# A change to a kernel

A Trainium2 kernel in raw Bass. Each change is traced through the code before it is run; then its result is given, and at the end why.

## The inputs

From the reference program:

~~~python
kernel_name = 'mk_xattn_seq_d2_seqx_r8_ad8e8a'
~~~

The reference program's inputs, by name, type and shape:

~~~text
x: float32 [16, 128, 128]
ctx_1024: float32 [16, 128, 128]
mask_Bx1x1xS2_if1: int32 [16, 1, 1, 128]
mask_Bx1xSxS2_if1: int32 [16, 1, 128, 128]
L0_xattn_sa_wq: float32 [128, 128]
L0_xattn_sa_bq: float32 [128]
L0_xattn_sa_wk: float32 [128, 128]
L0_xattn_sa_bk: float32 [128]
L0_xattn_sa_wv: float32 [128, 128]
L0_xattn_sa_bv: float32 [128]
L0_xattn_sa_wo: float32 [128, 128]
L0_xattn_sa_bo: float32 [128]
L0_xattn_ca_wq: float32 [128, 128]
L0_xattn_ca_bq: float32 [128]
L0_xattn_ca_wk: float32 [128, 128]
L0_xattn_ca_bk: float32 [128]
L0_xattn_ca_wv: float32 [128, 128]
L0_xattn_ca_bv: float32 [128]
L0_xattn_ca_wo: float32 [128, 128]
L0_xattn_ca_bo: float32 [128]
L0_xattn_ffn_w1: float32 [512, 128]
L0_xattn_ffn_b1: float32 [512]
L0_xattn_ffn_w2: float32 [128, 512]
L0_xattn_ffn_b2: float32 [128]
L0_xattn_ln1_g: float32 [128]
L0_xattn_ln1_b: float32 [128]
L0_xattn_ln2_g: float32 [128]
L0_xattn_ln2_b: float32 [128]
L0_xattn_ln3_g: float32 [128]
L0_xattn_ln3_b: float32 [128]
L1_xattn_Wq: float32 [128, 128]
L1_xattn_bq: float32 [128]
L1_xattn_Wk: float32 [128, 128]
L1_xattn_bk: float32 [128]
L1_xattn_Wv: float32 [128, 128]
L1_xattn_bv: float32 [128]
L1_xattn_Wo: float32 [128, 128]
L1_xattn_bo: float32 [128]
L1_xattn_ln_gamma: float32 [128]
L1_xattn_ln_beta: float32 [128]
~~~

## The kernel

This version passes the check below. Parts that the changes do not touch are left out, as marked.

~~~python
import concourse.bass as bass
from concourse import mybir
from contextlib import ExitStack
F32 = mybir.dt.float32
BF16 = mybir.dt.bfloat16
I32 = mybir.dt.int32
U32 = mybir.dt.uint32
ALU = mybir.AluOpType
ACT = mybir.ActivationFunctionType
AX = mybir.AxisListType
B, S, D, H, DK, FF = 16, 128, 128, 16, 8, 512
PAIRS = H // 2
LAYERS = 3
GB = 4
GT = GB * S
NG = B // GB
UNITS, GROUPS = LAYERS * B, LAYERS * NG
CH = H // 4
NPROD = 6
Q_PART = [0, 0, 0, 1, 1, 2]
K_PART = [0, 1, 2, 0, 1, 0]
MASK_ROW = 16 * NPROD
MAX_ROW = MASK_ROW + 1
K_SCORES = MAX_ROW
SCALE = float(1.0 / DK ** 0.5)
NEG = -float(2 ** 30)
EPS = 1e-5
STACKS = 3
PROBS = 6
LEAD = 3
WQ, WK, WV, WO, W1, W2 = 0, 3 * D, 6 * D, 9 * D, 12 * D, 12 * D + FF
WCOLS = W2 + FF
VBQ, VBK, VBV, VB1, VG, VB = 0, 3, 6, 9, 13, 16
VCOLS = 19
R_BOSA, R_G, R_B, R_BO = 0, 1, 5, 9
ROWS = 12
BK_S, BK_ST, BK_PV, BK_X, BK_G, BK_Y = 0, 2, 4, 5, 6, 7
def schedule():
    tasks = []
    for g in range(GROUPS):
        s = 4 * g
        tasks += [(s - 8, 2, "K", g), (s - 8, 3, "V", g), (s - 7, 3, "Q", g)]
        if g < NG:
            tasks += [(s - 7, 1, "A", g)]
        else:
            tasks += [(s - 7, 2, "X", g)]
        if g >= 2 * NG:
            tasks += [(s - 9, 0, "FX", g), (s - 9, 1, "H0", g), (s - 9, 2, "H1", g), (s - 9, 3, "H2", g),
                      (s - 8, 0, "H3", g), (s - 8, 1, "F2", g)]
    return sorted(tasks)
def build(nc, x_tok, x_t, ctx_t, mask_k, mask_qk, weights, vectors, rows, k_rows, q_rows, ident_in, out):
    tasks = schedule()
    index = {(kind, g): n for n, (_, _, kind, g) in enumerate(tasks)}
    at = {(slot, step): (kind, g) for slot, step, kind, g in tasks}
# ... lines 55 to 57 left out
    with ctx:
        def sb(name, shape, dt=F32):
            return ctx.enter_context(nc.sbuf_tensor(name, shape, dt))
        def sem(name):
            return ctx.enter_context(nc.semaphore(name))
        w = sb("w", [128, WCOLS])
        vec = sb("vec", [128, VCOLS])
        row = sb("row", [128, ROWS, D])
        ident = sb("ident", [128, 128])
        identb = sb("identb", [128, 128], BF16)
        xt = sb("xt", [128, B * S])
        ct = sb("ct", [128, B * S])
        res = sb("res", [128, B, D])
# ... lines 71 to 81 left out
        qst = [sb(f"qst{n}", [128, PAIRS, GT], BF16) for n in range(STACKS)]
        kst = [sb(f"kst{n}", [128, PAIRS, 2, GT], BF16) for n in range(STACKS)]
# ... lines 84 to 90 left out
        anyk = sb("anyk", [128, B], BF16)
        anyf = sb("anyf", [128, B])
        mqk = sb("mqk", [128, B, S], BF16)
        mk = sb("mk", [128, B, S], BF16)
        zrow = sb("zrow", [1, GT], BF16)
# ... lines 96 to 102 left out
        onT = sb("onT", [128, S])
        fin = sb("fin", [128, 2, GB, D])
        ps = ctx.enter_context(nc.psum_tensor("ps", [128, 8, 512], F32))
        mqk_in = norm[:, :, :].bitcast(I32)
        mk_in = hid[:, :, :].bitcast(I32).rearrange("p a (b k) -> p (a b) k", k=S)
        ld_w, ld_vec, ld_row, ld_id = sem("ld_w"), sem("ld_vec"), sem("ld_row"), sem("ld_id")
        ld_x, ld_c, ld_res, ld_mqk, ld_mk = sem("ld_x"), sem("ld_c"), sem("ld_res"), sem("ld_mqk"), sem("ld_mk")
        zeroed = [sem(f"zeroed{n}") for n in range(STACKS)]
        ld_rows = [sem(f"ld_rows{n}") for n in range(STACKS)]
        stacked = [sem(f"stacked{n}") for n in range(STACKS)]
        ident_ready, const_ready, masks_ready = sem("ident_ready"), sem("const_ready"), sem("masks_ready")
        mask_step, bias_rows = sem("mask_step"), sem("bias_rows")
        g_ready, g_evac = sem("g_ready"), sem("g_evac")
        s_ready, max_done = sem("s_ready"), sem("max_done")
        nparts_step, nparts_done, mt_ready, mt_evac = sem("nparts_step"), sem("nparts_done"), sem("mt_ready"), sem("mt_evac")
# ... lines 118 to 123 left out
        vareps_done, rstd_done, norm_done, gain_done, res_done = (
            sem("vareps_done"), sem("rstd_done"), sem("norm_done"), sem("gain_done"), sem("res_done"))
        p1 = {m: sem(f"part1_{m}") for m in "QK"}
        r1 = {m: sem(f"rest_{m}") for m in "QK"}
        p2 = {m: sem(f"part2_{m}") for m in "QK"}
        p3 = {m: sem(f"part3_{m}") for m in "QK"}
        fin_ready, stored = sem("fin_ready"), [sem("stored0"), sem("stored1")]
        def dmas_before(g):
            return sum(18 + (1 if mask_dma(o) else 0) for o in range(g % STACKS, g, STACKS))
        def mask_dma(g):
            return NG <= g < 2 * NG or 2 * NG <= g < 2 * NG + STACKS
        def all_stacked(g):
            return 16 * (dmas_before(g) + 18 + (1 if mask_dma(g) else 0))
        def norm_index(layer, g):
            return norm_order.index((layer, g))
# ... lines 139 to 146 left out
        for layer, g in norm_order:
# ... lines 148 to 150 left out
        block = ctx.enter_context(nc.Block())
        @block.sync
        def _(sp):
            sp.dma_start(xt[:, :], x_t).then_inc(ld_x, 16)
            sp.dma_start(w[:, :], weights).then_inc(ld_w, 16)
            sp.dma_start(vec[:, :], vectors).then_inc(ld_vec, 16)
            sp.dma_start(ident[:, :], ident_in).then_inc(ld_id, 16)
            sp.dma_start(mqk_in, mask_qk.rearrange("b q k -> q b k")).then_inc(ld_mqk, 16)
            for n in range(STACKS):
                sp.wait_ge(zeroed[n], 2)
                sp.dma_start(kst[n][MASK_ROW:128, :, :, :], k_rows).then_inc(ld_rows[n], 16)
                sp.dma_start(qst[n][MASK_ROW:128, :, :], q_rows).then_inc(ld_rows[n], 16)
                if n == 0:
                    sp.dma_start(res[:, :, :], x_tok.rearrange("b t d -> t b d")).then_inc(ld_res, 16)
                    sp.dma_start(row[:, :, :], rows.partition_broadcast(128)).then_inc(ld_row, 16)
                if n == 1:
                    sp.dma_start(ct[:, :], ctx_t).then_inc(ld_c, 16)
                    sp.dma_start(mk_in, mask_k.partition_broadcast(128)).then_inc(ld_mk, 16)
            def stack_free(g):
                if g >= STACKS:
                    sp.wait_ge(st_ready, 4 * CH * (g - STACKS + 1))
                else:
                    sp.wait_ge(ld_rows[g], 32)
            def stack_k(g, c):
                for a in range(2):
                    sp.dma_start(kst[g % STACKS][16 * c + 8 * a:16 * c + 8 * a + 8, :, a, :],
                                 part["K"][64 * a:64 * a + 64, K_PART[c], :]).then_inc(stacked[g % STACKS], 16)
            def stack_q(g, c):
                sp.dma_start(qst[g % STACKS][16 * c:16 * c + 16, :, :],
                             part["Q"][:, Q_PART[c], :]).then_inc(stacked[g % STACKS], 16)
            for s, i in steps:
                if i == 3 and 0 <= s + 2 < UNITS:
                    u = s + 2
                    g, b = u // 4, u % 4
                    sp.wait_ge(mt_evac, u + 1)
                    sp.dma_start(qst[g % STACKS][MAX_ROW:MAX_ROW + 6, :, b * S:(b + 1) * S],
                                 mt[:, u % 2, :]).then_inc(max_loaded[u % 2], 16)
                if (s + 7) % 4 == 0 and i == 3 or (s + 6) % 4 == 0 and i < 3:
                    g, n = ((s + 7) // 4, 0) if i == 3 else ((s + 6) // 4, i + 1)
                    if 0 <= g < GROUPS and n < 3:
                        if n == 0:
                            stack_free(g)
                            sp.wait_ge(p3["K"], g + 1)
                            if mask_dma(g):
                                src = zrow[0:1, :]
                                if g < 2 * NG:
                                    sp.wait_ge(bias_rows, 1)
                                    src = mk[0:1, :, :].rearrange("p b k -> p (b k)")[:, (g % NG) * GT:(g % NG + 1) * GT]
                                sp.dma_start(kst[g % STACKS][MASK_ROW:MASK_ROW + 1, :, :, :].rearrange("o p a t -> o (p a) t"),
                                             src.unsqueeze(1).to_broadcast([1, 2 * PAIRS, GT])).then_inc(stacked[g % STACKS], 16)
                        stack_k(g, 2 * n)
                        stack_k(g, 2 * n + 1)
                if (s + 5) % 4 == 0 and i < 3:
                    g = (s + 5) // 4
                    if 0 <= g < GROUPS:
                        if i == 0:
                            sp.wait_ge(p3["Q"], g + 1)
                        stack_q(g, 2 * i)
                        stack_q(g, 2 * i + 1)
                if i == 3 and 0 <= s - 3 and s - 3 < UNITS and s - 3 >= 2 * B and (s - 3) % 4 == 3:
                    g = (s - 3 - 2 * B) // 4
                    sp.wait_ge(fin_ready, g + 1)
                    sp.dma_start(out[GB * g:GB * g + GB].rearrange("b t d -> t b d"),
                                 fin[:, g % 2, :, :]).then_inc(stored[g % 2], 16)
            sp.wait_ge(stored[0], 16 * (NG // 2))
            sp.wait_ge(stored[1], 16 * (NG // 2))
        @block.tensor
        def _(pe):
            mm = nc.tensor.matmul
            def scores(u, i):
                g, b, n = u // 4, u % 4, CH * u + i
                q, k, tok = qst[g % STACKS], kst[g % STACKS], slice(b * S, (b + 1) * S)
                if b == 0 and i == 0:
                    pe.wait_ge(stacked[g % STACKS], all_stacked(g))
                    if g < STACKS:
                        pe.wait_ge(ld_rows[g], 32)
                if n >= 2:
                    pe.wait_ge(max_done, n - 1)
                bank = ps[:, BK_S + n % 2, :]
                masked = u < B
                if masked:
                    if n == 0:
                        pe.wait_ge(masks_ready, 1)
                        pe.wait_ge(ident_ready, 1)
                    mm(bank.rearrange("p (h k) -> p h k", h=4), identb[:, :],
                       mqk[:, u, :].unsqueeze(1).to_broadcast([128, 4, S]), start=True, stop=False, skip_group_check=True)
                for j in range(2):
                    p = 2 * i + j
                    last = mm(bank[:, 256 * j:256 * j + 256].rearrange("p (a k) -> p a k", a=2), q[0:K_SCORES, p, tok],
                              k[0:K_SCORES, p, :, tok], start=not masked, stop=True, skip_group_check=True)
                last.then_inc(s_ready, 1)
            def shifted_scores(u, i):
                g, b, n = u // 4, u % 4, CH * u + i
# ... lines 244 to 252 left out
                       identb[:, :].unsqueeze(1).to_broadcast([128, 4, S]), start=True, stop=False, skip_group_check=True)
                for c in range(4):
                    p, a = 2 * i + c // 2, c % 2
                    last = mm(bank[:, c * S:(c + 1) * S], k[:, p, a, tok], q[:, p, tok],
                              start=not masked, stop=True, skip_group_check=True)
                last.then_inc(st_ready, 1)
            def values(n):
                u, i = n // CH, n % CH
                g, b = u // 4, u % 4
                pe.wait_ge(exp_done, n + 1)
                if i == 0:
                    if b == 0:
                        pe.wait_ge(g_evac, index["V", g] + 1)
                    if u > 0:
                        pe.wait_ge(o9_evac, u)
                    else:
                        pe.wait_ge(const_ready, 1)
                for c in range(4):
                    last = mm(ps[32 * c:32 * c + 32, BK_PV, i * S:(i + 1) * S], vst[g % STACKS][:, b, 4 * i + c, :],
                              probs[:, n % PROBS, c, :], start=True, stop=True, tile_position=(0, 32 * c))
                last.then_inc(pv_done, 1)
            def transposed_rows(source_rows, g, n):
                pe.wait_ge(norm_done, n + 1)
                for b in range(GB):
                    last = nc.tensor.transpose(ps[:, BK_G, b * S:(b + 1) * S], source_rows[:, GB * (g % NG) + b, :], ident[:, :])
                return last
            def group_task(kind, g):
                layer, gg = g // NG, g % NG
                n = index[kind, g]
                if n > 0:
                    pe.wait_ge(g_evac, n)
                bank = ps[:, BK_G, :]
                ctxs = xt if layer == 0 else ct
                tok = slice(gg * GT, (gg + 1) * GT)
                if kind in "KV" and g == NG:
                    pe.wait_ge(ld_c, 16)
                if kind == "A":
                    pe.wait_ge(mask_step, 2)
                    pe.wait_ge(ident_ready, 1)
                    for b in range(GB):
                        last = mm(bank[:, b * S:(b + 1) * S], anyk[:, GB * gg + b:GB * gg + b + 1].to_broadcast([128, 128]),
                                  identb[:, :], start=True, stop=True)
                elif kind == "K":
                    if g == 0:
                        pe.wait_ge(ld_w, 16)
                        pe.wait_ge(ld_x, 16)
                    last = mm(bank, w[:, WK + layer * D:WK + (layer + 1) * D], ctxs[:, tok], start=True, stop=True)
                elif kind == "V":
                    for b in range(GB):
                        last = mm(bank[:, b * D:(b + 1) * D], ctxs[:, (GB * gg + b) * S:(GB * gg + b + 1) * S],
                                  w[:, WV + layer * D:WV + (layer + 1) * D], start=True, stop=True)
                elif kind == "Q":
                    if layer > 0:
                        pe.wait_ge(g_evac, index["X", g] + 1)
                    src = xt[:, tok] if layer == 0 else xg[:, :]
                    last = mm(bank, w[:, WQ + layer * D:WQ + (layer + 1) * D], src, start=True, stop=True)
                elif kind == "X":
                    last = transposed_rows(norm, g, norm_index(source[layer], gg))
                elif kind == "FX":
                    last = transposed_rows(norm, g, norm_index(1, gg))
                elif kind[0] == "H":
                    j = int(kind[1])
                    pe.wait_ge(g_evac, index["FX", g] + 1)
                    last = mm(bank, w[:, W1 + j * 128:W1 + (j + 1) * 128], xg[:, :], start=True, stop=True)
                else:
                    pe.wait_ge(g_evac, index["H3", g] + 1)
                    for b in range(GB):
                        for j in range(4):
                            last = mm(bank[:, b * D:(b + 1) * D], hid[:, j, b * S:(b + 1) * S],
                                      w[:, W2 + j * D:W2 + (j + 1) * D], start=j == 0, stop=j == 3)
                last.then_inc(g_ready, 1)
            for s, i in steps:
                if 0 <= s + LEAD < UNITS:
# ... lines 326 to 328 left out
                n = CH * s + i - 2
                if 0 <= n < CH * UNITS:
                    values(n)
                if i == 2 and 0 <= s + 2 < UNITS:
                    u = s + 2
                    pe.wait_ge(nparts_done, u + 1)
                    if u > 3:
# ... lines 336 to 338 left out
                    if u == 0:
                        pe.wait_ge(ident_ready, 1)
                    nc.tensor.transpose(ps[0:48, BK_X, 0:S // 2].bitcast(BF16), nparts[:, u % 2, :, :].rearrange("p n h -> p (n h)"),
                                        identb[:, :]).then_inc(mt_ready, 1)
                if i == 3 and 0 <= s - 1 < UNITS:
                    u = s - 1
                    pe.wait_ge(o9_evac, u + 1)
                    pe.wait_ge(mt_evac, min(u + 4, UNITS))
                    if u == 0:
                        pe.wait_ge(ld_id, 16)
                    for j in range(CH):
                        last = nc.tensor.transpose(ps[:, BK_X, j * S:(j + 1) * S], o9[:, j, :], ident[:, :])
                    last.then_inc(ox_ready, 1)
                if i == 1 and 0 <= s - 2 < UNITS:
                    u = s - 2
                    pe.wait_ge(onorm_done, u + 1)
                    if u > 0:
                        pe.wait_ge(resid_done, u)
                    nc.tensor.transpose(ps[:, BK_Y, 0:S], onorm[:, :], ident[:, :]).then_inc(ot_ready, 1)
                if i == 3 and 0 <= s - 2 < UNITS:
                    u = s - 2
                    layer = u // B
                    pe.wait_ge(ot_evac, u + 1)
                    mm(ps[:, BK_Y, S:2 * S], onT[:, :], w[:, WO + layer * D:WO + (layer + 1) * D],
                       start=True, stop=True).then_inc(wo_ready, 1)
                if (s, i) in at:
                    group_task(*at[s, i])
        @block.scalar
        def _(act):
            def evacuate(kind, g):
                layer, gg, n = g // NG, g % NG, index[kind, g]
                bank = ps[:, BK_G, :]
                if kind in ("Q", "F2"):
                    return
                act.wait_ge(g_ready, n + 1)
                if kind == "A":
                    if g > 0:
                        act.wait_ge(g_evac, index["Q", g - 1] + 1)
                    i_ = nc.scalar.activation(qscale[:, :], bank, ACT.Copy, scale=SCALE)
                elif kind == "K":
                    if g == 0:
                        act.wait_ge(ld_vec, 16)
                    else:
                        act.wait_ge(r1["K"], g)
                    i_ = nc.scalar.activation(full["K"][:, :], bank, ACT.Identity, bias=vec[:, VBK + layer:VBK + layer + 1])
                elif kind == "V":
                    if g >= STACKS:
                        act.wait_ge(pv_done, 4 * CH * (g - STACKS + 1))
                    if g == 0:
                        act.wait_ge(const_ready, 1)
                    i_ = nc.scalar.activation(vst[g % STACKS][:, :, :, 0:DK].rearrange("p b h d -> p (b h) d"),
                                              bank.rearrange("p (n d) -> p n d", d=DK), ACT.Copy)
                elif kind in ("X", "FX"):
                    m = 1 if kind == "FX" else (0 if layer == 1 else 2)
                    i_ = nc.scalar.activation(xg[:, :], bank, ACT.Identity, scale=vec[:, VG + m:VG + m + 1],
                                              bias=vec[:, VB + m:VB + m + 1])
                else:
                    j = int(kind[1])
                    i_ = nc.scalar.activation(hid[:, j, :], bank, ACT.Relu, bias=vec[:, VB1 + j:VB1 + j + 1])
                i_.then_inc(g_evac, 1)
            for s, i in steps:
# ... lines 400 to 405 left out
                if 0 <= s < UNITS:
# ... lines 407 to 410 left out
                    nc.scalar.activation(probs[:, n % PROBS, :, :].rearrange("p h q -> p (h q)"),
                                         ps[:, BK_ST + n % 2, :], ACT.Exp).then_inc(exp_done, 1)
                if (s, i) in at:
                    evacuate(*at[s, i])
                if i == 2 and 0 <= s + 2 < UNITS:
                    u = s + 2
                    act.wait_ge(mt_ready, u + 1)
                    if u >= 2:
                        act.wait_ge(max_loaded[u % 2], 16 * (u // 2))
                    nc.scalar.activation(mt[:, u % 2, :], ps[0:48, BK_X, 0:S // 2].bitcast(BF16), ACT.Copy).then_inc(mt_evac, 1)
                if i == 2 and 0 <= s - 2 < UNITS:
                    u = s - 2
# ... lines 423 to 428 left out
        def _(dve):
            v = nc.vector
            v.memset(kst[0][:, :, :, :].rearrange("p n a t -> p (n a t)").bitcast(U32), 0).then_inc(zeroed[0], 1)
            v.memset(qst[0][:, :, :].rearrange("p n t -> p (n t)").bitcast(U32), 0).then_inc(zeroed[0], 1)
            dve.wait_ge(ld_id, 16)
            v.tensor_copy(identb[:, :], ident[:, :]).then_inc(ident_ready, 1)
            dve.wait_ge(ld_mqk, 16)
            v.tensor_scalar(mqk[:, :, :], mqk_in, 0.0, NEG, ALU.is_equal, ALU.mult).then_inc(masks_ready, 1)
            dve.wait_ge(masks_ready, 1)
            v.tensor_reduce(anyf[:, :], mqk[:, :, :], AX.X, ALU.max).then_inc(mask_step, 1)
            dve.wait_ge(mask_step, 1)
            v.tensor_scalar(anyk[:, :], anyf[:, :], 0.0, None, ALU.is_ge).then_inc(mask_step, 1)
            def key_mask():
                dve.wait_ge(ld_mk, 16)
                v.tensor_scalar(mk[:, :, :], mk_in, 0.0, NEG, ALU.is_equal, ALU.mult).then_inc(bias_rows, 1)
                dve.wait_ge(bias_rows, 1)
                dve.wait_ge(mask_step, 2)
                v.tensor_reduce(anyf[:, :], mk[:, :, :], AX.X, ALU.max).then_inc(mask_step, 1)
                dve.wait_ge(mask_step, 3)
                v.tensor_scalar(cscale[:, :], anyf[:, :], 0.0, SCALE, ALU.is_ge, ALU.mult).then_inc(mask_step, 1)
            def normalize(n, sums, stats, group):
                dve.wait_ge(rstd_done, n + 1)
                for b in range(GB):
                    last = v.tensor_scalar(norm[:, GB * group + b, :], sums[:, b, :], stats[:, b, 0:1],
                                           rstd[:, n % 2, b:b + 1], ALU.subtract, ALU.mult)
                last.then_inc(norm_done, 1)
            def first_part(m, g):
                if m == "K":
                    dve.wait_ge(g_evac, index["K", g] + 1)
                else:
                    dve.wait_ge(g_evac, index["Q", g] + 1)
                if g > 0:
                    dve.wait_ge(stacked[(g - 1) % STACKS], all_stacked(g - 1))
                v.tensor_copy(part[m][:, 0, :], full[m][:, :]).then_inc(p1[m], 1)
            def second_part(m, g):
                dve.wait_ge(r1[m], g + 1)
                v.tensor_copy(part[m][:, 1, :], rest[m][:, :]).then_inc(p2[m], 1)
            for s, i in steps:
# ... lines 467 to 500 left out
                if i == 2 and 0 <= s - 3 < UNITS and (s - 3) % 4 == 3:
                    u = s - 3
                    layer, gg = u // B, (u // 4) % NG
                    dve.wait_ge(mv_done, u + 1)
                    if layer == 0 and gg == 0:
                        dve.wait_ge(masks_ready, 1)
                    if layer > 0:
                        before = ("F" if layer == 2 else layer - 1, gg)
                        dve.wait_ge(gain_done, norm_order.index(before) + 2)
                    normalize(norm_index(layer, gg), rsum[:, 0, :, :], mv, gg)
                kind, g = at.get((s, i), ("", 0))
                if kind == "Q":
# ... lines 513 to 518 left out
                    if g == 0:
                        dve.wait_ge(ld_vec, 16)
                    if layer == 0:
                        dve.wait_ge(g_evac, index["A", g] + 1)
                        i_ = v.scalar_tensor_tensor(full["Q"][:, :], bank, bias, qscale[:, :], ALU.add, ALU.mult)
                    elif layer == 1:
                        if g == NG:
                            dve.wait_ge(mask_step, 4)
                        i_ = v.scalar_tensor_tensor(
                            full["Q"][:, :].rearrange("p (b t) -> p b t", b=GB), bank.rearrange("p (b t) -> p b t", b=GB), bias,
                            cscale[:, GB * (g % NG):GB * (g % NG) + GB].unsqueeze(2).to_broadcast([128, GB, S]), ALU.add, ALU.mult)
                    else:
                        i_ = v.tensor_scalar(full["Q"][:, :], bank, bias, SCALE, ALU.add, ALU.mult)
# ... lines 532 to 546 left out
                if i == 0 and at.get((s - 1, 1), ("", 0))[0] == "F2":
                    g = at[s - 1, 1][1]
                    dve.wait_ge(gain_done, norm_index(1, g % NG) + 2)
                    dve.wait_ge(fmv_done, g - 2 * NG + 1)
                    normalize(norm_index("F", g % NG), rsum[:, 1, :, :], fmv, g % NG)
                for m, slot, step, do in (("K", 7, 0, first_part), ("K", 7, 2, second_part),
                                          ("Q", 6, 1, first_part), ("Q", 6, 3, second_part)):
                    if i == step and (s + slot) % 4 == 0 and 0 <= (s + slot) // 4 < GROUPS:
                        do(m, (s + slot) // 4)
                if s == -1 and i == 0:
                    key_mask()
        @block.gpsimd
        def _(pool):
            gp = nc.gpsimd
            for n in range(STACKS):
                last = gp.memset(vst[n][:, :, :, DK:32].rearrange("p b h d -> p (b h) d"), 1.0)
                if n == 0:
                    gp.memset(mhalf[:, :], -0.5)
                    gp.memset(zrow[:, :], 0.0)
                if n > 0:
                    gp.memset(kst[n][:, :, :, :].rearrange("p n a t -> p (n a t)").bitcast(U32), 0).then_inc(zeroed[n], 1)
                    gp.memset(qst[n][:, :, :].rearrange("p n t -> p (n t)").bitcast(U32), 0).then_inc(zeroed[n], 1)
            last.then_inc(const_ready, 1)
            def gain_row(j):
                return row[:, R_G + j, :].unsqueeze(1).to_broadcast([128, GB, D])
            def offset_row(j):
                return row[:, R_B + j, :].unsqueeze(1).to_broadcast([128, GB, D])
            pool.wait_ge(ld_row, 16)
            for j in range(3):
                last = gp.tensor_tensor(row[:, R_B + j, :], row[:, R_B + j, :], row[:, R_BO + j, :], ALU.add)
            last.then_inc(gain_done, 1)
            pool.wait_ge(ld_res, 16)
            for g in range(NG):
                gp.tensor_tensor(res[:, GB * g:GB * g + GB, :], res[:, GB * g:GB * g + GB, :],
                                 row[:, R_BOSA, :].unsqueeze(1).to_broadcast([128, GB, D]), ALU.add).then_inc(res_done, 1)
            def deviation(n, stats):
                if n > 1:
                    pool.wait_ge(norm_done, n - 1)
                gp.tensor_scalar(vareps[:, n % 2, :].unsqueeze(2), stats[:, :, 1:2], EPS, None, ALU.add).then_inc(vareps_done, 1)
                pool.wait_ge(vareps_done, n + 1)
                gp.tensor_tensor(rstd[:, n % 2, :], vareps[:, n % 2, :], mhalf[:, :], ALU.pow).then_inc(rstd_done, 1)
            def affine(n, layer, gg):
                j = {0: 0, 1: 1, "F": 2, 2: 3}[layer]
                pool.wait_ge(norm_done, n + 1)
                if layer == 2:
                    dst = fin[:, gg % 2, :, :]
                    if gg >= 2:
                        pool.wait_ge(stored[gg % 2], 16 * (gg // 2))
                else:
                    dst = res[:, GB * gg:GB * gg + GB, :]
                gp.tensor_tensor(dst, norm[:, GB * gg:GB * gg + GB, :], gain_row(j), ALU.mult).then_inc(gain_done, 1)
                pool.wait_ge(gain_done, n + 2)
                gp.tensor_tensor(dst, dst, offset_row(j), ALU.add).then_inc(fin_ready if layer == 2 else res_done, 1)
            for s, i in steps:
# ... lines 601 to 619 left out
                if i == 2 and at.get((s, 1), ("", 0))[0] == "F2":
                    g = at[s, 1][1]
                    pool.wait_ge(fmv_done, g - 2 * NG + 1)
                    deviation(norm_index("F", g % NG), fmv)
                if i == 2 and 0 <= s - 3 < UNITS and (s - 3) % 4 == 3:
                    u = s - 3
                    affine(norm_index(u // B, (u // 4) % NG), u // B, (u // 4) % NG)
                if i == 0 and at.get((s - 1, 1), ("", 0))[0] == "F2":
                    g = at[s - 1, 1][1]
                    affine(norm_index("F", g % NG), "F", g % NG)
                for m, slot, step in (("K", 7, 0), ("Q", 6, 1)):
                    if i == step and (s + slot) % 4 == 0 and 0 <= (s + slot) // 4 < GROUPS:
                        g = (s + slot) // 4
                        pool.wait_ge(p1[m], g + 1)
                        if g > 0:
                            pool.wait_ge(p2[m], g)
                            pool.wait_ge(p3[m], g)
                        gp.tensor_tensor(rest[m][:, :], full[m][:, :], part[m][:, 0, :], ALU.subtract).then_inc(r1[m], 1)
                for m, slot, step in (("K", 7, 2), ("Q", 6, 3)):
                    if i == step and (s + slot) % 4 == 0 and 0 <= (s + slot) // 4 < GROUPS:
# ... lines 640 to 642 left out
def kernel(**inputs):
# ... lines 644 to 648 left out
    a = {k: _np.asarray(v) for k, v in inputs.items()}
    def to_rows(wt):
        return wt.reshape(PAIRS, 2, DK, D).transpose(3, 1, 2, 0).reshape(D, D)
    def to_col(bias):
        return bias.reshape(PAIRS, 2, DK).transpose(1, 2, 0).reshape(D, 1)
    att = [("L0_xattn_sa_w", "L0_xattn_sa_b"), ("L0_xattn_ca_w", "L0_xattn_ca_b"), ("L1_xattn_W", "L1_xattn_b")]
    weights = _np.concatenate(
        [to_rows(a[wn + "q"]) for wn, _ in att] + [to_rows(a[wn + "k"]) for wn, _ in att]
        + [a[wn + "v"].T for wn, _ in att] + [a[wn + "o"].T for wn, _ in att]
        + [a["L0_xattn_ffn_w1"].T]
        + [a["L0_xattn_ffn_w2"].T.reshape(4, 128, D).transpose(1, 0, 2).reshape(128, FF)], axis=1)
    vectors = _np.concatenate(
# ... lines 661 to 665 left out
    rows = _np.stack(
        [a["L0_xattn_sa_bo"]] + [a[f"L0_xattn_ln{n}_g"] for n in (1, 2, 3)] + [a["L1_xattn_ln_gamma"]]
        + [a[f"L0_xattn_ln{n}_b"] for n in (1, 2, 3)] + [a["L1_xattn_ln_beta"]]
        + [a["L0_xattn_ca_bo"], a["L0_xattn_ffn_b2"], a["L1_xattn_bo"]])
    k_rows = _np.zeros((32, PAIRS, 2, GT), _ml.bfloat16)
    for n in range(3):
        for h in range(2):
            k_rows[1 + 2 * n + h, :, h, :] = 1
    q_rows = _np.zeros((32, PAIRS, GT), _ml.bfloat16)
    q_rows[0] = 1
    arrays = {
        "x_tok": a["x"], "x_t": a["x"].transpose(2, 0, 1).reshape(D, B * S),
        "ctx_t": a["ctx_1024"].transpose(2, 0, 1).reshape(D, B * S),
        "mask_k": a["mask_Bx1x1xS2_if1"].reshape(B, S), "mask_qk": a["mask_Bx1xSxS2_if1"].reshape(B, S, S),
        "weights": weights, "vectors": vectors, "rows": rows, "k_rows": k_rows, "q_rows": q_rows,
        "ident": _np.eye(128, dtype=_np.float32),
    }
    arrays = {k: _np.ascontiguousarray(v) for k, v in arrays.items()}
    nc = _bacc.Bacc("TRN2", target_bir_lowering=False, num_devices=1)
    args = [nc.dram_tensor("in_" + k, v.shape, _mybir.dt.from_np(v.dtype), kind="ExternalInput").ap() for k, v in arrays.items()]
    args.append(nc.dram_tensor("out_0", (B, S, D), _mybir.dt.float32, kind="ExternalOutput").ap())
# ... lines 687 to 690 left out
~~~

## The check

Each version is built for the chip and then run in the instruction-level simulator with its race detector on. The run must end, and the outputs must be finite and agree with the reference within bounds. A version can fail by a data race, a semaphore race, a deadlock, NaN or inf, wrong values, a read of memory that it has not written, or a refusal by the build. The simulator fills memory that was never written with NaN and refuses most reads of bytes that still belong to an earlier tile.

## Change 1, to the kernel above

~~~diff
--- before.py
+++ after.py
@@ -22,13 +22,15 @@
 MASK_ROW = 16 * NPROD
 MAX_ROW = MASK_ROW + 1
 K_SCORES = MAX_ROW
+K_SHIFTED = MAX_ROW + 6
 SCALE = float(1.0 / DK ** 0.5)
 NEG = -float(2 ** 30)
 EPS = 1e-5
 STACKS = 3
 PROBS = 6
 LEAD = 3
-WQ, WK, WV, WO, W1, W2 = 0, 3 * D, 6 * D, 9 * D, 12 * D, 12 * D + FF
+WQ, WK, WV, WO, WL = 0, D, 2 * D, 3 * D, 4 * D
+W1, W2 = LAYERS * WL, LAYERS * WL + FF
 WCOLS = W2 + FF
 VBQ, VBK, VBV, VB1, VG, VB = 0, 3, 6, 9, 13, 16
 VCOLS = 19
@@ -48,7 +50,7 @@
             tasks += [(s - 9, 0, "FX", g), (s - 9, 1, "H0", g), (s - 9, 2, "H1", g), (s - 9, 3, "H2", g),
                       (s - 8, 0, "H3", g), (s - 8, 1, "F2", g)]
     return sorted(tasks)
-def build(nc, x_tok, x_t, ctx_t, mask_k, mask_qk, weights, vectors, rows, k_rows, q_rows, ident_in, out):
+def build(nc, x_tok, x_t, ctx_t, mask_k, mask_qk, weights, vectors, rows, k_rows, ident_in, out):
     tasks = schedule()
     index = {(kind, g): n for n, (_, _, kind, g) in enumerate(tasks)}
     at = {(slot, step): (kind, g) for slot, step, kind, g in tasks}
@@ -106,12 +108,14 @@
         mqk_in = norm[:, :, :].bitcast(I32)
         mk_in = hid[:, :, :].bitcast(I32).rearrange("p a (b k) -> p (a b) k", k=S)
         ld_w, ld_vec, ld_row, ld_id = sem("ld_w"), sem("ld_vec"), sem("ld_row"), sem("ld_id")
-        ld_x, ld_c, ld_res, ld_mqk, ld_mk = sem("ld_x"), sem("ld_c"), sem("ld_res"), sem("ld_mqk"), sem("ld_mk")
+        ld_x, ld_c, ld_res, ld_mk = sem("ld_x"), sem("ld_c"), sem("ld_res"), sem("ld_mk")
+        ld_mqk = [sem(f"ld_mqk{g}") for g in range(NG)]
         zeroed = [sem(f"zeroed{n}") for n in range(STACKS)]
+        q_ones = [sem(f"q_ones{n}") for n in range(STACKS)]
         ld_rows = [sem(f"ld_rows{n}") for n in range(STACKS)]
         stacked = [sem(f"stacked{n}") for n in range(STACKS)]
         ident_ready, const_ready, masks_ready = sem("ident_ready"), sem("const_ready"), sem("masks_ready")
-        mask_step, bias_rows = sem("mask_step"), sem("bias_rows")
+        mask_step, flags_ready, bias_rows = sem("mask_step"), sem("flags_ready"), sem("bias_rows")
         g_ready, g_evac = sem("g_ready"), sem("g_evac")
         s_ready, max_done = sem("s_ready"), sem("max_done")
         nparts_step, nparts_done, mt_ready, mt_evac = sem("nparts_step"), sem("nparts_done"), sem("mt_ready"), sem("mt_evac")
@@ -151,26 +155,35 @@
         block = ctx.enter_context(nc.Block())
         @block.sync
         def _(sp):
-            sp.dma_start(xt[:, :], x_t).then_inc(ld_x, 16)
-            sp.dma_start(w[:, :], weights).then_inc(ld_w, 16)
+            sp.dma_start(w[:, 0:WL], weights[:, 0:WL]).then_inc(ld_w, 16)
+            sp.dma_start(xt[:, 0:GT], x_t[:, 0:GT]).then_inc(ld_x, 16)
             sp.dma_start(vec[:, :], vectors).then_inc(ld_vec, 16)
             sp.dma_start(ident[:, :], ident_in).then_inc(ld_id, 16)
-            sp.dma_start(mqk_in, mask_qk.rearrange("b q k -> q b k")).then_inc(ld_mqk, 16)
-            for n in range(STACKS):
-                sp.wait_ge(zeroed[n], 2)
-                sp.dma_start(kst[n][MASK_ROW:128, :, :, :], k_rows).then_inc(ld_rows[n], 16)
-                sp.dma_start(qst[n][MASK_ROW:128, :, :], q_rows).then_inc(ld_rows[n], 16)
-                if n == 0:
-                    sp.dma_start(res[:, :, :], x_tok.rearrange("b t d -> t b d")).then_inc(ld_res, 16)
-                    sp.dma_start(row[:, :, :], rows.partition_broadcast(128)).then_inc(ld_row, 16)
-                if n == 1:
-                    sp.dma_start(ct[:, :], ctx_t).then_inc(ld_c, 16)
-                    sp.dma_start(mk_in, mask_k.partition_broadcast(128)).then_inc(ld_mk, 16)
+            def query_mask(g):
+                sp.dma_start(mqk_in[:, GB * g:GB * g + GB, :], mask_qk[GB * g:GB * g + GB].rearrange("b q k -> q b k"))\
+                    .then_inc(ld_mqk[g], 16)
+            def max_rows(n):
+                sp.wait_ge(zeroed[n], 1)
+                sp.dma_start(kst[n][MAX_ROW:K_SHIFTED, :, :, :], k_rows).then_inc(ld_rows[n], 16)
+            query_mask(0)
+            max_rows(0)
+            sp.dma_start(xt[:, GT:B * S], x_t[:, GT:B * S]).then_inc(ld_x, 16)
+            query_mask(1)
+            def later_loads():
+                sp.dma_start(row[:, :, :], rows.partition_broadcast(128)).then_inc(ld_row, 16)
+                sp.dma_start(res[:, :, :], x_tok.rearrange("b t d -> t b d")).then_inc(ld_res, 16)
+                for n in range(1, STACKS):
+                    max_rows(n)
+                query_mask(2)
+                query_mask(3)
+                sp.dma_start(ct[:, :], ctx_t).then_inc(ld_c, 16)
+                sp.dma_start(mk_in, mask_k.partition_broadcast(128)).then_inc(ld_mk, 16)
+                sp.dma_start(w[:, WL:WCOLS], weights[:, WL:WCOLS]).then_inc(ld_w, 16)
             def stack_free(g):
                 if g >= STACKS:
                     sp.wait_ge(st_ready, 4 * CH * (g - STACKS + 1))
                 else:
-                    sp.wait_ge(ld_rows[g], 32)
+                    sp.wait_ge(ld_rows[g], 16)
             def stack_k(g, c):
                 for a in range(2):
                     sp.dma_start(kst[g % STACKS][16 * c + 8 * a:16 * c + 8 * a + 8, :, a, :],
@@ -185,28 +198,33 @@
                     sp.wait_ge(mt_evac, u + 1)
                     sp.dma_start(qst[g % STACKS][MAX_ROW:MAX_ROW + 6, :, b * S:(b + 1) * S],
                                  mt[:, u % 2, :]).then_inc(max_loaded[u % 2], 16)
-                if (s + 7) % 4 == 0 and i == 3 or (s + 6) % 4 == 0 and i < 3:
-                    g, n = ((s + 7) // 4, 0) if i == 3 else ((s + 6) // 4, i + 1)
-                    if 0 <= g < GROUPS and n < 3:
+                for n, slot, step in ((0, 7, 1), (1, 7, 3), (2, 6, 1)):
+                    g = (s + slot) // 4
+                    if i == step and (s + slot) % 4 == 0 and 0 <= g < GROUPS:
                         if n == 0:
                             stack_free(g)
-                            sp.wait_ge(p3["K"], g + 1)
-                            if mask_dma(g):
-                                src = zrow[0:1, :]
-                                if g < 2 * NG:
-                                    sp.wait_ge(bias_rows, 1)
-                                    src = mk[0:1, :, :].rearrange("p b k -> p (b k)")[:, (g % NG) * GT:(g % NG + 1) * GT]
-                                sp.dma_start(kst[g % STACKS][MASK_ROW:MASK_ROW + 1, :, :, :].rearrange("o p a t -> o (p a) t"),
-                                             src.unsqueeze(1).to_broadcast([1, 2 * PAIRS, GT])).then_inc(stacked[g % STACKS], 16)
-                        stack_k(g, 2 * n)
-                        stack_k(g, 2 * n + 1)
-                if (s + 5) % 4 == 0 and i < 3:
-                    g = (s + 5) // 4
-                    if 0 <= g < GROUPS:
-                        if i == 0:
-                            sp.wait_ge(p3["Q"], g + 1)
-                        stack_q(g, 2 * i)
-                        stack_q(g, 2 * i + 1)
+                            if g < STACKS:
+                                sp.wait_ge(q_ones[g], 1)
+                        sp.wait_ge((p1["K"], p2["K"], p3["K"])[n], g + 1)
+                        for c in range(NPROD):
+                            if K_PART[c] == n:
+                                stack_k(g, c)
+                        if n == 0 and mask_dma(g):
+                            src = zrow[0:1, :]
+                            if g < 2 * NG:
+                                sp.wait_ge(bias_rows, 1)
+                                src = mk[0:1, :, :].rearrange("p b k -> p (b k)")[:, (g % NG) * GT:(g % NG + 1) * GT]
+                            sp.dma_start(kst[g % STACKS][MASK_ROW:MASK_ROW + 1, :, :, :].rearrange("o p a t -> o (p a) t"),
+                                         src.unsqueeze(1).to_broadcast([1, 2 * PAIRS, GT])).then_inc(stacked[g % STACKS], 16)
+                for n, slot, step in ((0, 6, 2), (1, 5, 0), (2, 5, 1)):
+                    g = (s + slot) // 4
+                    if i == step and (s + slot) % 4 == 0 and 0 <= g < GROUPS:
+                        sp.wait_ge((p1["Q"], p2["Q"], p3["Q"])[n], g + 1)
+                        for c in range(NPROD):
+                            if Q_PART[c] == n:
+                                stack_q(g, c)
+                if (s, i) == (-5, 1):
+                    later_loads()
                 if i == 3 and 0 <= s - 3 and s - 3 < UNITS and s - 3 >= 2 * B and (s - 3) % 4 == 3:
                     g = (s - 3 - 2 * B) // 4
                     sp.wait_ge(fin_ready, g + 1)
@@ -223,15 +241,14 @@
                 if b == 0 and i == 0:
                     pe.wait_ge(stacked[g % STACKS], all_stacked(g))
                     if g < STACKS:
-                        pe.wait_ge(ld_rows[g], 32)
+                        pe.wait_ge(ld_rows[g], 16)
                 if n >= 2:
                     pe.wait_ge(max_done, n - 1)
                 bank = ps[:, BK_S + n % 2, :]
                 masked = u < B
                 if masked:
-                    if n == 0:
-                        pe.wait_ge(masks_ready, 1)
-                        pe.wait_ge(ident_ready, 1)
+                    if b == 0 and i == 0:
+                        pe.wait_ge(masks_ready, g + 1)
                     mm(bank.rearrange("p (h k) -> p h k", h=4), identb[:, :],
                        mqk[:, u, :].unsqueeze(1).to_broadcast([128, 4, S]), start=True, stop=False, skip_group_check=True)
                 for j in range(2):
@@ -253,7 +270,7 @@
                        identb[:, :].unsqueeze(1).to_broadcast([128, 4, S]), start=True, stop=False, skip_group_check=True)
                 for c in range(4):
                     p, a = 2 * i + c // 2, c % 2
-                    last = mm(bank[:, c * S:(c + 1) * S], k[:, p, a, tok], q[:, p, tok],
+                    last = mm(bank[:, c * S:(c + 1) * S], k[0:K_SHIFTED, p, a, tok], q[0:K_SHIFTED, p, tok],
                               start=not masked, stop=True, skip_group_check=True)
                 last.then_inc(st_ready, 1)
             def values(n):
@@ -284,10 +301,13 @@
                 bank = ps[:, BK_G, :]
                 ctxs = xt if layer == 0 else ct
                 tok = slice(gg * GT, (gg + 1) * GT)
-                if kind in "KV" and g == NG:
+                if kind == "K" and g == 1:
+                    pe.wait_ge(ld_x, 32)
+                if kind == "K" and g == NG:
                     pe.wait_ge(ld_c, 16)
+                    pe.wait_ge(ld_w, 32)
                 if kind == "A":
-                    pe.wait_ge(mask_step, 2)
+                    pe.wait_ge(flags_ready, gg + 1)
                     pe.wait_ge(ident_ready, 1)
                     for b in range(GB):
                         last = mm(bank[:, b * S:(b + 1) * S], anyk[:, GB * gg + b:GB * gg + b + 1].to_broadcast([128, 128]),
@@ -296,16 +316,16 @@
                     if g == 0:
                         pe.wait_ge(ld_w, 16)
                         pe.wait_ge(ld_x, 16)
-                    last = mm(bank, w[:, WK + layer * D:WK + (layer + 1) * D], ctxs[:, tok], start=True, stop=True)
+                    last = mm(bank, w[:, layer * WL + WK:layer * WL + WK + D], ctxs[:, tok], start=True, stop=True)
                 elif kind == "V":
                     for b in range(GB):
                         last = mm(bank[:, b * D:(b + 1) * D], ctxs[:, (GB * gg + b) * S:(GB * gg + b + 1) * S],
-                                  w[:, WV + layer * D:WV + (layer + 1) * D], start=True, stop=True)
+                                  w[:, layer * WL + WV:layer * WL + WV + D], start=True, stop=True)
                 elif kind == "Q":
                     if layer > 0:
                         pe.wait_ge(g_evac, index["X", g] + 1)
                     src = xt[:, tok] if layer == 0 else xg[:, :]
-                    last = mm(bank, w[:, WQ + layer * D:WQ + (layer + 1) * D], src, start=True, stop=True)
+                    last = mm(bank, w[:, layer * WL + WQ:layer * WL + WQ + D], src, start=True, stop=True)
                 elif kind == "X":
                     last = transposed_rows(norm, g, norm_index(source[layer], gg))
                 elif kind == "FX":
@@ -329,7 +349,7 @@
                 n = CH * s + i - 2
                 if 0 <= n < CH * UNITS:
                     values(n)
-                if i == 2 and 0 <= s + 2 < UNITS:
+                if i == 1 and 0 <= s + 2 < UNITS:
                     u = s + 2
                     pe.wait_ge(nparts_done, u + 1)
                     if u > 3:
@@ -349,7 +369,7 @@
                     for j in range(CH):
                         last = nc.tensor.transpose(ps[:, BK_X, j * S:(j + 1) * S], o9[:, j, :], ident[:, :])
                     last.then_inc(ox_ready, 1)
-                if i == 1 and 0 <= s - 2 < UNITS:
+                if i == 2 and 0 <= s - 2 < UNITS:
                     u = s - 2
                     pe.wait_ge(onorm_done, u + 1)
                     if u > 0:
@@ -359,7 +379,7 @@
                     u = s - 2
                     layer = u // B
                     pe.wait_ge(ot_evac, u + 1)
-                    mm(ps[:, BK_Y, S:2 * S], onT[:, :], w[:, WO + layer * D:WO + (layer + 1) * D],
+                    mm(ps[:, BK_Y, S:2 * S], onT[:, :], w[:, layer * WL + WO:layer * WL + WO + D],
                        start=True, stop=True).then_inc(wo_ready, 1)
                 if (s, i) in at:
                     group_task(*at[s, i])
@@ -412,7 +432,7 @@
                                          ps[:, BK_ST + n % 2, :], ACT.Exp).then_inc(exp_done, 1)
                 if (s, i) in at:
                     evacuate(*at[s, i])
-                if i == 2 and 0 <= s + 2 < UNITS:
+                if i == 1 and 0 <= s + 2 < UNITS:
                     u = s + 2
                     act.wait_ge(mt_ready, u + 1)
                     if u >= 2:
@@ -429,22 +449,24 @@
         def _(dve):
             v = nc.vector
             v.memset(kst[0][:, :, :, :].rearrange("p n a t -> p (n a t)").bitcast(U32), 0).then_inc(zeroed[0], 1)
-            v.memset(qst[0][:, :, :].rearrange("p n t -> p (n t)").bitcast(U32), 0).then_inc(zeroed[0], 1)
             dve.wait_ge(ld_id, 16)
             v.tensor_copy(identb[:, :], ident[:, :]).then_inc(ident_ready, 1)
-            dve.wait_ge(ld_mqk, 16)
-            v.tensor_scalar(mqk[:, :, :], mqk_in, 0.0, NEG, ALU.is_equal, ALU.mult).then_inc(masks_ready, 1)
-            dve.wait_ge(masks_ready, 1)
-            v.tensor_reduce(anyf[:, :], mqk[:, :, :], AX.X, ALU.max).then_inc(mask_step, 1)
-            dve.wait_ge(mask_step, 1)
-            v.tensor_scalar(anyk[:, :], anyf[:, :], 0.0, None, ALU.is_ge).then_inc(mask_step, 1)
+            def query_mask(g):
+                own = slice(GB * g, GB * g + GB)
+                dve.wait_ge(ld_mqk[g], 16)
+                v.tensor_scalar(mqk[:, own, :], mqk_in[:, own, :], 0.0, NEG, ALU.is_equal, ALU.mult).then_inc(masks_ready, 1)
+                dve.wait_ge(masks_ready, g + 1)
+                v.tensor_reduce(anyf[:, own], mqk[:, own, :], AX.X, ALU.max).then_inc(mask_step, 1)
+                dve.wait_ge(mask_step, g + 1)
+                v.tensor_scalar(anyk[:, own], anyf[:, own], 0.0, None, ALU.is_ge).then_inc(flags_ready, 1)
+            query_mask(0)
             def key_mask():
                 dve.wait_ge(ld_mk, 16)
                 v.tensor_scalar(mk[:, :, :], mk_in, 0.0, NEG, ALU.is_equal, ALU.mult).then_inc(bias_rows, 1)
                 dve.wait_ge(bias_rows, 1)
-                dve.wait_ge(mask_step, 2)
+                dve.wait_ge(flags_ready, NG)
                 v.tensor_reduce(anyf[:, :], mk[:, :, :], AX.X, ALU.max).then_inc(mask_step, 1)
-                dve.wait_ge(mask_step, 3)
+                dve.wait_ge(mask_step, NG + 1)
                 v.tensor_scalar(cscale[:, :], anyf[:, :], 0.0, SCALE, ALU.is_ge, ALU.mult).then_inc(mask_step, 1)
             def normalize(n, sums, stats, group):
                 dve.wait_ge(rstd_done, n + 1)
@@ -503,7 +525,7 @@
                     layer, gg = u // B, (u // 4) % NG
                     dve.wait_ge(mv_done, u + 1)
                     if layer == 0 and gg == 0:
-                        dve.wait_ge(masks_ready, 1)
+                        dve.wait_ge(masks_ready, NG)
                     if layer > 0:
                         before = ("F" if layer == 2 else layer - 1, gg)
                         dve.wait_ge(gain_done, norm_order.index(before) + 2)
@@ -523,7 +545,7 @@
                         i_ = v.scalar_tensor_tensor(full["Q"][:, :], bank, bias, qscale[:, :], ALU.add, ALU.mult)
                     elif layer == 1:
                         if g == NG:
-                            dve.wait_ge(mask_step, 4)
+                            dve.wait_ge(mask_step, NG + 2)
                         i_ = v.scalar_tensor_tensor(
                             full["Q"][:, :].rearrange("p (b t) -> p b t", b=GB), bank.rearrange("p (b t) -> p b t", b=GB), bias,
                             cscale[:, GB * (g % NG):GB * (g % NG) + GB].unsqueeze(2).to_broadcast([128, GB, S]), ALU.add, ALU.mult)
@@ -553,7 +575,9 @@
                                           ("Q", 6, 1, first_part), ("Q", 6, 3, second_part)):
                     if i == step and (s + slot) % 4 == 0 and 0 <= (s + slot) // 4 < GROUPS:
                         do(m, (s + slot) // 4)
-                if s == -1 and i == 0:
+                if i == 3 and s in (-5, -2, 0):
+                    query_mask({-5: 1, -2: 2, 0: 3}[s])
+                if s == 3 and i == 1:
                     key_mask()
         @block.gpsimd
         def _(pool):
@@ -563,22 +587,23 @@
                 if n == 0:
                     gp.memset(mhalf[:, :], -0.5)
                     gp.memset(zrow[:, :], 0.0)
+                gp.memset(qst[n][:, :, :].rearrange("p n t -> p (n t)"), 1.0).then_inc(q_ones[n], 1)
                 if n > 0:
                     gp.memset(kst[n][:, :, :, :].rearrange("p n a t -> p (n a t)").bitcast(U32), 0).then_inc(zeroed[n], 1)
-                    gp.memset(qst[n][:, :, :].rearrange("p n t -> p (n t)").bitcast(U32), 0).then_inc(zeroed[n], 1)
             last.then_inc(const_ready, 1)
             def gain_row(j):
                 return row[:, R_G + j, :].unsqueeze(1).to_broadcast([128, GB, D])
             def offset_row(j):
                 return row[:, R_B + j, :].unsqueeze(1).to_broadcast([128, GB, D])
-            pool.wait_ge(ld_row, 16)
-            for j in range(3):
-                last = gp.tensor_tensor(row[:, R_B + j, :], row[:, R_B + j, :], row[:, R_BO + j, :], ALU.add)
-            last.then_inc(gain_done, 1)
-            pool.wait_ge(ld_res, 16)
-            for g in range(NG):
-                gp.tensor_tensor(res[:, GB * g:GB * g + GB, :], res[:, GB * g:GB * g + GB, :],
-                                 row[:, R_BOSA, :].unsqueeze(1).to_broadcast([128, GB, D]), ALU.add).then_inc(res_done, 1)
+            def residual_rows():
+                pool.wait_ge(ld_row, 16)
+                for j in range(3):
+                    last = gp.tensor_tensor(row[:, R_B + j, :], row[:, R_B + j, :], row[:, R_BO + j, :], ALU.add)
+                last.then_inc(gain_done, 1)
+                pool.wait_ge(ld_res, 16)
+                for g in range(NG):
+                    gp.tensor_tensor(res[:, GB * g:GB * g + GB, :], res[:, GB * g:GB * g + GB, :],
+                                     row[:, R_BOSA, :].unsqueeze(1).to_broadcast([128, GB, D]), ALU.add).then_inc(res_done, 1)
             def deviation(n, stats):
                 if n > 1:
                     pool.wait_ge(norm_done, n - 1)
@@ -627,6 +652,8 @@
                 if i == 0 and at.get((s - 1, 1), ("", 0))[0] == "F2":
                     g = at[s - 1, 1][1]
                     affine(norm_index("F", g % NG), "F", g % NG)
+                if (s, i) == (-2, 2):
+                    residual_rows()
                 for m, slot, step in (("K", 7, 0), ("Q", 6, 1)):
                     if i == step and (s + slot) % 4 == 0 and 0 <= (s + slot) // 4 < GROUPS:
                         g = (s + slot) // 4
@@ -653,8 +680,7 @@
         return bias.reshape(PAIRS, 2, DK).transpose(1, 2, 0).reshape(D, 1)
     att = [("L0_xattn_sa_w", "L0_xattn_sa_b"), ("L0_xattn_ca_w", "L0_xattn_ca_b"), ("L1_xattn_W", "L1_xattn_b")]
     weights = _np.concatenate(
-        [to_rows(a[wn + "q"]) for wn, _ in att] + [to_rows(a[wn + "k"]) for wn, _ in att]
-        + [a[wn + "v"].T for wn, _ in att] + [a[wn + "o"].T for wn, _ in att]
+        [m for wn, _ in att for m in (to_rows(a[wn + "q"]), to_rows(a[wn + "k"]), a[wn + "v"].T, a[wn + "o"].T)]
         + [a["L0_xattn_ffn_w1"].T]
         + [a["L0_xattn_ffn_w2"].T.reshape(4, 128, D).transpose(1, 0, 2).reshape(128, FF)], axis=1)
     vectors = _np.concatenate(
@@ -667,17 +693,15 @@
         [a["L0_xattn_sa_bo"]] + [a[f"L0_xattn_ln{n}_g"] for n in (1, 2, 3)] + [a["L1_xattn_ln_gamma"]]
         + [a[f"L0_xattn_ln{n}_b"] for n in (1, 2, 3)] + [a["L1_xattn_ln_beta"]]
         + [a["L0_xattn_ca_bo"], a["L0_xattn_ffn_b2"], a["L1_xattn_bo"]])
-    k_rows = _np.zeros((32, PAIRS, 2, GT), _ml.bfloat16)
+    k_rows = _np.zeros((6, PAIRS, 2, GT), _ml.bfloat16)
     for n in range(3):
         for h in range(2):
-            k_rows[1 + 2 * n + h, :, h, :] = 1
-    q_rows = _np.zeros((32, PAIRS, GT), _ml.bfloat16)
-    q_rows[0] = 1
+            k_rows[2 * n + h, :, h, :] = 1
     arrays = {
         "x_tok": a["x"], "x_t": a["x"].transpose(2, 0, 1).reshape(D, B * S),
         "ctx_t": a["ctx_1024"].transpose(2, 0, 1).reshape(D, B * S),
         "mask_k": a["mask_Bx1x1xS2_if1"].reshape(B, S), "mask_qk": a["mask_Bx1xSxS2_if1"].reshape(B, S, S),
-        "weights": weights, "vectors": vectors, "rows": rows, "k_rows": k_rows, "q_rows": q_rows,
+        "weights": weights, "vectors": vectors, "rows": rows, "k_rows": k_rows,
         "ident": _np.eye(128, dtype=_np.float32),
     }
     arrays = {k: _np.ascontiguousarray(v) for k, v in arrays.items()}
~~~

### Trace

1. The hunks in order:
- Constants: adds `K_SHIFTED` (97 + 6 = 103); regroups the weights per layer with `WL` = 512, so `W1` = 1536.
- `build` and host: `q_rows` goes; `k_rows` shrinks to 6 rows.
- Semaphores: `ld_mqk` becomes four; `q_ones` and `flags_ready` are new.
- Sync prologue: `w`, `xt` and the masks load in pieces; `later_loads` runs at (-5, 1).
- Sync loop: stacking follows each part (`p1`, `p2`, `p3`).
- Tensor: new wait values, new weight columns, 103-row shifted matmuls; the `nparts` transpose moves to i == 1 and the `onorm` transpose to i == 2.
- Scalar: the `mt` copy moves to i == 1.
- Vector: per-group `query_mask`; `key_mask` moves to (3, 1).
- GpSimd: fills `qst` with 1.0; `residual_rows` runs at (-2, 2).

2. Weight layout. The host order per layer is q, k, v, o, each 128 columns. Layer 1's K is at 512 + 128 = 640, matching `layer * WL + WK`. WO of layer 2 is at 1408..1536, and `W1` starts at 1536. The columns agree.

3. `ld_w`. The first DMA covers columns 0:512 and adds 16. The second is issued in `later_loads` at (-5, 1). Can its increments meet `pe.wait_ge(ld_w, 16)` for K of group 0? Before (-5, 1), sync executes `sp.wait_ge((p1["K"], ...)[n], g + 1)` with n = 0, g = 0 at s = -7. `p1["K"]` follows `first_part`, which waits for `g_evac` of K0, which follows `g_ready`, which follows the matmul behind the wait on 16. The second DMA is therefore issued after that wait has passed, and 32 for g == NG needs both DMAs complete.

4. `ld_x`. The first DMA is `sp.dma_start(xt[:, 0:GT], x_t[:, 0:GT]).then_inc(ld_x, 16)`. The second is `sp.dma_start(xt[:, GT:B * S], x_t[:, GT:B * S]).then_inc(ld_x, 16)`, also in the prologue. Does an equivalent chain exist? Between them sync issues `vec`, `ident`, `query_mask(0)` and `max_rows(0)`. The only wait is `sp.wait_ge(zeroed[0], 1)`, met by Vector's first memset of `kst[0]`, which waits for no load. Nothing makes sync wait for the first `ld_x` DMA, nor for Tensor's `pe.wait_ge(ld_x, 16)`.

5. Values of `ld_x`. The range is 0 to 32, with both DMAs allowed in flight together. Each is spread over up to 16 DMA engines that post their own increments. The Trainium skill on DMA queues says that completion is not FIFO per issuing engine, and that when two DMAs in flight share a semaphore, a wait for the first count can be filled by the later one's early completions. For example, 12 from the first and 4 from the second make 16, while part of `xt[:, 0:512]` has not landed. K0 would then multiply by unwritten columns. The later issue of the second DMA makes this unlikely in time but does not order it.

6. Could another wait before K0's matmul cover the first `xt` piece? K0 waits `ld_w` 16, which is a different DMA, and `ld_x` 16. It has no `g_evac` wait if it is task 0 (slot -8, step 2 of g = 0, first after sorting), so `n > 0` is false. No such cover is printed. The later `if kind == "K" and g == 1: pe.wait_ge(ld_x, 32)` is sound for group 1 but comes after K0, V0 and Q0 have read group 0's columns.

7. `ld_mqk` and `ld_rows`. Each `ld_mqk[g]` and each `ld_rows[n]` has one DMA and a wait of 16. `masks_ready` is raised only by Vector, once per group; its waits of g + 1 and NG match. `mask_step` reaches 4 from `query_mask` and then 6 from `key_mask`, which `NG + 2` = 6 matches. `flags_ready` at NG orders the last read of `anyf` before `key_mask` rewrites it.

8. `qst` and `kst` initialisation. `gp.memset(qst[n]...)` sets all rows to 1, so row 96 is the mask multiplier. Sync waits `q_ones[g]` for g < 3 before stacking, so Q rows and max rows land after it. For `kst`, sync waits `zeroed[n]`, loads rows 97..102, then `stack_free` waits for `ld_rows` at 16. Shifted matmuls read rows 0:103: 96 product rows, a mask row and six max rows, all written. `k_rows[2 * n + h]` drops the former leading mask row, so rows 97..102 receive the same pattern.

9. Stacking by part. `K_PART` gives parts 0, 1, 2 with 3, 2, 1 products; Q's counts are likewise 3, 2, 1. The total stays 12 K DMAs and 6 Q DMAs, 18 per group, as `dmas_before` expects. At g = 0, part 0 waits `p1` at (-7, 1), part 1 `p2` at (-7, 3), part 2 `p3` at (-6, 1). `first_part(m, g)` waits for all of g - 1's stacking before overwriting `part`, so no early overwrite arises; a middle group such as g = 5 follows the same chain.

10. Deferred loads and deadlock. `max_rows(1)` and `(2)` wait for GpSimd memsets that depend on nothing. Vector's `query_mask(1)` is at (-5, 3) for a DMA already in the prologue; groups 2 and 3 are at (-2, 3) and (0, 3), after `later_loads`. `A` of g = 3 is at (5, 1). `key_mask` at (3, 1) precedes the bias row stacking of g = 4 at (9, 1). `normalize` first writes the `norm` staging at (6, 2) and waits `masks_ready` NG. `residual_rows` at (-2, 2) waits for loads issued at (-5, 1). No cycle shows.

11. Moved transposes. The Tensor `nparts` transpose and the Scalar `mt` copy both move to i == 1, and sync still loads at i == 3 behind `mt_evac`. The producer of `nparts_done`, the wait under `u > 3` and the consumer of `ot_ready` are in left-out lines, as are parts of `scores`, `shifted_scores` and `kernel`; nothing is concluded from them. The removed `ident_ready` wait in `scores` is covered by task A0 on the same queue at (-7, 1). The removed V wait at g == NG is covered by K, which precedes it by one step.

12. Weighing. The one fault established is in steps 4 to 6: the partial wait `pe.wait_ge(ld_x, 16)` can be met by increments of two unordered DMAs. It lies at the first K projection, ahead of everything else, and does not depend on which DMA happens to land first if the detector judges ordering. The consequence could be stale or unwritten columns, but the fault first visible is the semaphore itself. The forecast is a semaphore race; the remaining doubt is whether the detector takes two DMAs of one queue as ordered.

Verdict before the run: it fails with a semaphore race (chance of passing: 22 in 100).

### Result

The version failed with a semaphore race.

~~~text
SemaphoreRace: SP (I-59) increments semaphore 104:ld_x from 16 to 32 and is not ordered after PE (I-496)'s wait for it >= 16, which can be met by SP (I-53) (incremented it to 16) and also by this update: on hardware the wait may pass after either.
~~~

## Trying a fix

Steps 4 to 6 found this fault. SP (I-53) is the load of `xt[:, 0:GT]`, SP (I-59) that of `xt[:, GT:B * S]`, and PE (I-496) is K0's `pe.wait_ge(ld_x, 16)`. The second load needs a semaphore of its own, which leaves its early issue intact.

~~~diff
--- before.py
+++ after.py
@@ -110,4 +110,5 @@
         ld_w, ld_vec, ld_row, ld_id = sem("ld_w"), sem("ld_vec"), sem("ld_row"), sem("ld_id")
         ld_x, ld_c, ld_res, ld_mk = sem("ld_x"), sem("ld_c"), sem("ld_res"), sem("ld_mk")
+        ld_x_rest = sem("ld_x_rest")
         ld_mqk = [sem(f"ld_mqk{g}") for g in range(NG)]
         zeroed = [sem(f"zeroed{n}") for n in range(STACKS)]
@@ -168,5 +169,5 @@
             query_mask(0)
             max_rows(0)
-            sp.dma_start(xt[:, GT:B * S], x_t[:, GT:B * S]).then_inc(ld_x, 16)
+            sp.dma_start(xt[:, GT:B * S], x_t[:, GT:B * S]).then_inc(ld_x_rest, 16)
             query_mask(1)
             def later_loads():
@@ -303,5 +304,5 @@
                 tok = slice(gg * GT, (gg + 1) * GT)
                 if kind == "K" and g == 1:
-                    pe.wait_ge(ld_x, 32)
+                    pe.wait_ge(ld_x_rest, 16)
                 if kind == "K" and g == NG:
                     pe.wait_ge(ld_c, 16)
~~~

Each `xt` load now owns one semaphore and each wait asks for its full 16, so no other increment can meet either. K1 still waits before any task reads the later columns. `ld_w` stays shared, but its second load follows K0's wait through `p1["K"]`. One more semaphore is a small risk. The larger one is a fault hidden so far, in the moved transposes or the stacking by part, where some waits are in left-out lines. Chance of passing: 79 in 100.

The patched version passed the check.

The run confirms that the patched program ends with values within bounds and that its detector reports no race; the patched version was not run on a chip. The patch cures the fault: each piece of `xt` has its own count, and both loads keep their place in the queue, so nothing of the change is given up. `ld_w` stays shared and passed too, so no other place needed mending.

## Why change 1 failed

The rule stands in the message and in the Trainium skill on DMA: increments of two DMAs in flight on one semaphore can together fill a count before the first DMA has fully landed. Where a wait asks for less than the total, it is safe to share the semaphore only where the later increment, which that wait does not count, is ordered after the wait or after the increments that the wait counted. By that rule a chip can be harmed; how likely that is was not run. Before the change, one DMA loaded `xt` whole on `ld_x`.

The trace in hindsight. The forecast was right. Steps 4 to 6 decided it, and they hold. Step 11 is wrong in one detail: it counts `scores` among the code with left-out parts, while the body of `scores` is printed whole; `shifted_scores` is the one that is cut. The result settles the doubt of step 12: the detector does not take these two DMAs of one queue as ordered. Step 3's finding that `ld_w` is ordered is borne out by the patched version, which passed with both weight loads still on `ld_w`. Step 11 left the producer of `nparts_done` and other left-out lines open and rested nothing on them.

To carry over. When one load is split into several DMAs that keep one semaphore and some wait asks for less than the total, check that each piece which that wait does not count is issued only after the wait has passed, or after the pieces that it counts have landed; otherwise the uncounted piece needs a semaphore other than the one waited on.
